# First tile's small-table lookups moved from indirect DMA to one-hot matmuls, with fields reordered by vocabulary and the layer-1 sum over d folded into the G product

A Trainium2 kernel in raw Bass, reviewed for correctness before it was run.

## The reference

~~~python
import numpy as np
import jax
import jax.numpy as jnp
def _softmax(x, axis=-1):
    return jax.nn.softmax(x, axis=axis)
def _gelu(x):
    return jax.nn.gelu(x, approximate=True)
def _silu(x):
    return jax.nn.silu(x)
def _sigmoid(x):
    return jax.nn.sigmoid(x)
def _layernorm(x, axis=-1, eps=1e-05):
    m = jnp.mean(x, axis=axis, keepdims=True)
    v = jnp.var(x, axis=axis, keepdims=True)
    return (x - m) / jnp.sqrt(v + eps)
def _scatter_add(tgt, idx, src, axis=0):
    return tgt.at[idx].add(src)
def _segment_sum(src, seg, n):
    return jax.ops.segment_sum(src, seg, n)
kernel_name = 'mk_dlrm_tower_d1_rec_r8_08083e'
def setup_inputs(seed: int=0):
    np.random.seed(seed)
    _w = jnp.asarray
    def _rec_inputs():
        import jax
        import jax.numpy as jnp
        _tk = jax.random.key(seed)
        dense_ctx = jax.random.normal(jax.random.fold_in(_tk, 190), (512, 16), jnp.float32)
        ids = jnp.stack([jax.random.randint(jax.random.fold_in(_tk, 200 + f), (512,), 0, v, jnp.int32) for f, v in enumerate([12500, 1000, 1000, 125000, 125000, 12500, 12500, 1250, 125000, 12500, 12500, 12500, 1250, 125000, 1250, 1000, 1000, 125000, 1000, 12500, 1000, 1250, 1250, 1000, 12500, 125000, 125000, 125000, 1250, 1000, 12500, 12500, 1000, 1000, 1250, 1250, 12500, 1000, 12500])], axis=1)
        tbl_0 = 0.05 * jax.random.normal(jax.random.fold_in(_tk, 500 + 0), (12500, 16), jnp.float32)
        tbl_1 = 0.05 * jax.random.normal(jax.random.fold_in(_tk, 500 + 1), (1000, 16), jnp.float32)
        tbl_2 = 0.05 * jax.random.normal(jax.random.fold_in(_tk, 500 + 2), (1000, 16), jnp.float32)
        tbl_3 = 0.05 * jax.random.normal(jax.random.fold_in(_tk, 500 + 3), (125000, 16), jnp.float32)
        tbl_4 = 0.05 * jax.random.normal(jax.random.fold_in(_tk, 500 + 4), (125000, 16), jnp.float32)
        tbl_5 = 0.05 * jax.random.normal(jax.random.fold_in(_tk, 500 + 5), (12500, 16), jnp.float32)
        tbl_6 = 0.05 * jax.random.normal(jax.random.fold_in(_tk, 500 + 6), (12500, 16), jnp.float32)
        tbl_7 = 0.05 * jax.random.normal(jax.random.fold_in(_tk, 500 + 7), (1250, 16), jnp.float32)
        tbl_8 = 0.05 * jax.random.normal(jax.random.fold_in(_tk, 500 + 8), (125000, 16), jnp.float32)
        tbl_9 = 0.05 * jax.random.normal(jax.random.fold_in(_tk, 500 + 9), (12500, 16), jnp.float32)
        tbl_10 = 0.05 * jax.random.normal(jax.random.fold_in(_tk, 500 + 10), (12500, 16), jnp.float32)
        tbl_11 = 0.05 * jax.random.normal(jax.random.fold_in(_tk, 500 + 11), (12500, 16), jnp.float32)
        tbl_12 = 0.05 * jax.random.normal(jax.random.fold_in(_tk, 500 + 12), (1250, 16), jnp.float32)
        tbl_13 = 0.05 * jax.random.normal(jax.random.fold_in(_tk, 500 + 13), (125000, 16), jnp.float32)
        tbl_14 = 0.05 * jax.random.normal(jax.random.fold_in(_tk, 500 + 14), (1250, 16), jnp.float32)
        tbl_15 = 0.05 * jax.random.normal(jax.random.fold_in(_tk, 500 + 15), (1000, 16), jnp.float32)
        tbl_16 = 0.05 * jax.random.normal(jax.random.fold_in(_tk, 500 + 16), (1000, 16), jnp.float32)
        tbl_17 = 0.05 * jax.random.normal(jax.random.fold_in(_tk, 500 + 17), (125000, 16), jnp.float32)
        tbl_18 = 0.05 * jax.random.normal(jax.random.fold_in(_tk, 500 + 18), (1000, 16), jnp.float32)
        tbl_19 = 0.05 * jax.random.normal(jax.random.fold_in(_tk, 500 + 19), (12500, 16), jnp.float32)
        tbl_20 = 0.05 * jax.random.normal(jax.random.fold_in(_tk, 500 + 20), (1000, 16), jnp.float32)
        tbl_21 = 0.05 * jax.random.normal(jax.random.fold_in(_tk, 500 + 21), (1250, 16), jnp.float32)
        tbl_22 = 0.05 * jax.random.normal(jax.random.fold_in(_tk, 500 + 22), (1250, 16), jnp.float32)
        tbl_23 = 0.05 * jax.random.normal(jax.random.fold_in(_tk, 500 + 23), (1000, 16), jnp.float32)
        tbl_24 = 0.05 * jax.random.normal(jax.random.fold_in(_tk, 500 + 24), (12500, 16), jnp.float32)
        tbl_25 = 0.05 * jax.random.normal(jax.random.fold_in(_tk, 500 + 25), (125000, 16), jnp.float32)
        tbl_26 = 0.05 * jax.random.normal(jax.random.fold_in(_tk, 500 + 26), (125000, 16), jnp.float32)
        tbl_27 = 0.05 * jax.random.normal(jax.random.fold_in(_tk, 500 + 27), (125000, 16), jnp.float32)
        tbl_28 = 0.05 * jax.random.normal(jax.random.fold_in(_tk, 500 + 28), (1250, 16), jnp.float32)
        tbl_29 = 0.05 * jax.random.normal(jax.random.fold_in(_tk, 500 + 29), (1000, 16), jnp.float32)
        tbl_30 = 0.05 * jax.random.normal(jax.random.fold_in(_tk, 500 + 30), (12500, 16), jnp.float32)
        tbl_31 = 0.05 * jax.random.normal(jax.random.fold_in(_tk, 500 + 31), (12500, 16), jnp.float32)
        tbl_32 = 0.05 * jax.random.normal(jax.random.fold_in(_tk, 500 + 32), (1000, 16), jnp.float32)
        tbl_33 = 0.05 * jax.random.normal(jax.random.fold_in(_tk, 500 + 33), (1000, 16), jnp.float32)
        tbl_34 = 0.05 * jax.random.normal(jax.random.fold_in(_tk, 500 + 34), (1250, 16), jnp.float32)
        tbl_35 = 0.05 * jax.random.normal(jax.random.fold_in(_tk, 500 + 35), (1250, 16), jnp.float32)
        tbl_36 = 0.05 * jax.random.normal(jax.random.fold_in(_tk, 500 + 36), (12500, 16), jnp.float32)
        tbl_37 = 0.05 * jax.random.normal(jax.random.fold_in(_tk, 500 + 37), (1000, 16), jnp.float32)
        tbl_38 = 0.05 * jax.random.normal(jax.random.fold_in(_tk, 500 + 38), (12500, 16), jnp.float32)
        _rk = jax.random.fold_in(_tk, 7)
        W_top1 = 0.0606339 * jax.random.normal(jax.random.fold_in(_tk, 801), (272, 512), jnp.float32)
        W_top2 = 0.0441942 * jax.random.normal(jax.random.fold_in(_tk, 802), (512, 256), jnp.float32)
        W_top3 = 0.0625 * jax.random.normal(jax.random.fold_in(_tk, 803), (256, 1), jnp.float32)
        b_top1 = jnp.zeros((512,), jnp.float32)
        b_top2 = jnp.zeros((256,), jnp.float32)
        return (dense_ctx, ids, tbl_0, tbl_1, tbl_2, tbl_3, tbl_4, tbl_5, tbl_6, tbl_7, tbl_8, tbl_9, tbl_10, tbl_11, tbl_12, tbl_13, tbl_14, tbl_15, tbl_16, tbl_17, tbl_18, tbl_19, tbl_20, tbl_21, tbl_22, tbl_23, tbl_24, tbl_25, tbl_26, tbl_27, tbl_28, tbl_29, tbl_30, tbl_31, tbl_32, tbl_33, tbl_34, tbl_35, tbl_36, tbl_37, tbl_38, W_top1, b_top1, W_top2, b_top2, W_top3)
    dense_ctx, ids, tbl_0, tbl_1, tbl_2, tbl_3, tbl_4, tbl_5, tbl_6, tbl_7, tbl_8, tbl_9, tbl_10, tbl_11, tbl_12, tbl_13, tbl_14, tbl_15, tbl_16, tbl_17, tbl_18, tbl_19, tbl_20, tbl_21, tbl_22, tbl_23, tbl_24, tbl_25, tbl_26, tbl_27, tbl_28, tbl_29, tbl_30, tbl_31, tbl_32, tbl_33, tbl_34, tbl_35, tbl_36, tbl_37, tbl_38, W_top1, b_top1, W_top2, b_top2, W_top3 = _rec_inputs()
    def _L0_rec_setup():
        import jax, jax.numpy as jnp
        import numpy as np
        B, M0, D = (256, 39, 16)
        CIN_SIZE = [128, 128]
        def _cin(inputs, weights):
            X0 = inputs
            Xi = inputs
            res = []
            for W in weights:
                mi = Xi.shape[1]
                z = jnp.einsum('bmd,bnd->bdmn', X0, Xi)
                z = z.reshape(z.shape[0], z.shape[1], M0 * mi)
                Xi = jnp.einsum('bdp,po->bod', z, W)
                res.append(Xi)
            res = jnp.concatenate(res, axis=1)
            return jnp.sum(res, axis=-1)
        key = jax.random.key(seed)
        k1, k2, k3 = jax.random.split(key, 3)
        inputs = jax.random.normal(k1, (B, M0, D), dtype=jnp.float32)
        W0 = jax.random.normal(k2, (M0 * M0, CIN_SIZE[0]), dtype=jnp.float32) * 0.05
        W1 = jax.random.normal(k3, (M0 * CIN_SIZE[0], CIN_SIZE[1]), dtype=jnp.float32) * 0.05
        return {'inputs': inputs, 'W0': W0, 'W1': W1}
    _L0_rec_all = _L0_rec_setup()
    _L0_rec_in = {k: v for k, v in _L0_rec_all.items() if k in ('W0', 'W1')}
    del _L0_rec_all
    return {'dense_ctx': dense_ctx, 'ids': ids, 'tbl_0': tbl_0, 'tbl_1': tbl_1, 'tbl_2': tbl_2, 'tbl_3': tbl_3, 'tbl_4': tbl_4, 'tbl_5': tbl_5, 'tbl_6': tbl_6, 'tbl_7': tbl_7, 'tbl_8': tbl_8, 'tbl_9': tbl_9, 'tbl_10': tbl_10, 'tbl_11': tbl_11, 'tbl_12': tbl_12, 'tbl_13': tbl_13, 'tbl_14': tbl_14, 'tbl_15': tbl_15, 'tbl_16': tbl_16, 'tbl_17': tbl_17, 'tbl_18': tbl_18, 'tbl_19': tbl_19, 'tbl_20': tbl_20, 'tbl_21': tbl_21, 'tbl_22': tbl_22, 'tbl_23': tbl_23, 'tbl_24': tbl_24, 'tbl_25': tbl_25, 'tbl_26': tbl_26, 'tbl_27': tbl_27, 'tbl_28': tbl_28, 'tbl_29': tbl_29, 'tbl_30': tbl_30, 'tbl_31': tbl_31, 'tbl_32': tbl_32, 'tbl_33': tbl_33, 'tbl_34': tbl_34, 'tbl_35': tbl_35, 'tbl_36': tbl_36, 'tbl_37': tbl_37, 'tbl_38': tbl_38, 'W_top1': W_top1, 'b_top1': b_top1, 'W_top2': W_top2, 'b_top2': b_top2, 'W_top3': W_top3, 'L0_rec_W0': _L0_rec_in['W0'], 'L0_rec_W1': _L0_rec_in['W1']}
def reference(dense_ctx, ids, tbl_0, tbl_1, tbl_2, tbl_3, tbl_4, tbl_5, tbl_6, tbl_7, tbl_8, tbl_9, tbl_10, tbl_11, tbl_12, tbl_13, tbl_14, tbl_15, tbl_16, tbl_17, tbl_18, tbl_19, tbl_20, tbl_21, tbl_22, tbl_23, tbl_24, tbl_25, tbl_26, tbl_27, tbl_28, tbl_29, tbl_30, tbl_31, tbl_32, tbl_33, tbl_34, tbl_35, tbl_36, tbl_37, tbl_38, W_top1, b_top1, W_top2, b_top2, W_top3, L0_rec_W0, L0_rec_W1):
    import jax
    import jax.numpy as jnp
    def _L0_rec_ref(inputs, W0, W1):
        import jax, jax.numpy as jnp
        import numpy as np
        B, M0, D = (256, 39, 16)
        CIN_SIZE = [128, 128]
        def _cin(inputs, weights):
            X0 = inputs
            Xi = inputs
            res = []
            for W in weights:
                mi = Xi.shape[1]
                z = jnp.einsum('bmd,bnd->bdmn', X0, Xi)
                z = z.reshape(z.shape[0], z.shape[1], M0 * mi)
                Xi = jnp.einsum('bdp,po->bod', z, W)
                res.append(Xi)
            res = jnp.concatenate(res, axis=1)
            return jnp.sum(res, axis=-1)
        return _cin(inputs, [W0, W1])
    e = jnp.stack([tbl_0[ids[:, 0]], tbl_1[ids[:, 1]], tbl_2[ids[:, 2]], tbl_3[ids[:, 3]], tbl_4[ids[:, 4]], tbl_5[ids[:, 5]], tbl_6[ids[:, 6]], tbl_7[ids[:, 7]], tbl_8[ids[:, 8]], tbl_9[ids[:, 9]], tbl_10[ids[:, 10]], tbl_11[ids[:, 11]], tbl_12[ids[:, 12]], tbl_13[ids[:, 13]], tbl_14[ids[:, 14]], tbl_15[ids[:, 15]], tbl_16[ids[:, 16]], tbl_17[ids[:, 17]], tbl_18[ids[:, 18]], tbl_19[ids[:, 19]], tbl_20[ids[:, 20]], tbl_21[ids[:, 21]], tbl_22[ids[:, 22]], tbl_23[ids[:, 23]], tbl_24[ids[:, 24]], tbl_25[ids[:, 25]], tbl_26[ids[:, 26]], tbl_27[ids[:, 27]], tbl_28[ids[:, 28]], tbl_29[ids[:, 29]], tbl_30[ids[:, 30]], tbl_31[ids[:, 31]], tbl_32[ids[:, 32]], tbl_33[ids[:, 33]], tbl_34[ids[:, 34]], tbl_35[ids[:, 35]], tbl_36[ids[:, 36]], tbl_37[ids[:, 37]], tbl_38[ids[:, 38]]], axis=1)
    z = _L0_rec_ref(e, L0_rec_W0, L0_rec_W1)
    z = z.reshape(z.shape[0], -1)
    h = jnp.concatenate([z, dense_ctx], axis=1)
    h = jnp.maximum(h @ W_top1 + b_top1, 0.0)
    h = jnp.maximum(h @ W_top2 + b_top2, 0.0)
    y = h @ W_top3
    return y
_drawn_inputs = setup_inputs
def setup_inputs(seed=0):
    import zlib
    import numpy as np
    out = dict(_drawn_inputs(seed))
    spreads = {'b_top1': (0.0, 0.1), 'b_top2': (0.0, 0.1)}
    factors = {'tbl_0': 4.942,
     'tbl_1': 5.101,
     'tbl_2': 4.864,
     'tbl_3': 4.873,
     'tbl_4': 5.143,
     'tbl_5': 4.903,
     'tbl_6': 5.067,
     'tbl_7': 4.871,
     'tbl_8': 5.047,
     'tbl_9': 4.518,
     'tbl_10': 5.315,
     'tbl_11': 5.006,
     'tbl_12': 4.722,
     'tbl_13': 4.46,
     'tbl_14': 4.842,
     'tbl_15': 4.922,
     'tbl_16': 5.229,
     'tbl_17': 4.786,
     'tbl_18': 5.01,
     'tbl_19': 5.135,
     'tbl_20': 5.068,
     'tbl_21': 4.809,
     'tbl_22': 4.665,
     'tbl_23': 5.066,
     'tbl_24': 4.719,
     'tbl_25': 4.984,
     'tbl_26': 5.107,
     'tbl_27': 5.217,
     'tbl_28': 4.994,
     'tbl_29': 4.974,
     'tbl_30': 4.624,
     'tbl_31': 4.531,
     'tbl_32': 5.21,
     'tbl_33': 4.817,
     'tbl_34': 5.193,
     'tbl_35': 4.868,
     'tbl_36': 4.767,
     'tbl_37': 5.013,
     'tbl_38': 5.348,
     'L0_rec_W1': 5.187}
    for name, (base, spread) in spreads.items():
        noise = np.random.default_rng([zlib.crc32(name.encode()), seed]).standard_normal(out[name].shape)
        drawn = base * np.exp(spread * noise) if base else spread * noise
        out[name] = jnp.asarray(drawn.astype(out[name].dtype))
    for name, factor in factors.items():
        out[name] = (out[name] * factor).astype(out[name].dtype)
    return out
~~~

## The kernel before

This version passed the check below.

~~~python
import numpy as np
import concourse.bass as bass
from concourse import mybir
from contextlib import ExitStack
FIELDS, DIM, BATCH, CIN = 39, 16, 512, 128
TILE = 128
TILES = BATCH // TILE
CHUNKS = 4
CB = TILE // CHUNKS
COLS = CB * DIM
SHIFTS = 3
KT = 7
ROWS = SHIFTS * FIELDS
LAST_ROWS = 2 * FIELDS
PERIODIC = ROWS + KT - 1
GB = 128 // DIM
GROUPS = CB // GB
CTX, H1, H2 = 16, 512, 256
H1T, H2T = H1 // 128, H2 // 128
def dlrm_tower(nc, tables, ids, ctx_t, w0_pq, w0_qp, w1, wt1, bt1, wt2, bt2, wt3, ident_c, diag_c, out):
    fp32, i32 = mybir.dt.float32, mybir.dt.int32
    ALU, ACT, AX = mybir.AluOpType, mybir.ActivationFunctionType, mybir.AxisListType
    ctx = ExitStack()
    with ctx:
        def sb(name, shape, dt=fp32):
            return ctx.enter_context(nc.sbuf_tensor(name, shape, dt))
        def sem(name):
            return ctx.enter_context(nc.semaphore(name))
        def sems(name, n):
            return [sem(f"{name}{i}") for i in range(n)]
        ids_sb = sb("ids_sb", [TILE, TILES, FIELDS], i32)
        emb = sb("emb", [TILE, TILES, FIELDS, DIM])
        emb_wrap = sb("emb_wrap", [TILE, PERIODIC, DIM])
        periodic = sb("periodic", [PERIODIC, CHUNKS, CB, DIM])
        left = sb("left", [ROWS, CHUNKS, CB, DIM])
        pairs = sb("pairs", [128, CHUNKS, KT, COLS])
        x1 = sb("x1", [CIN, 2, CB, DIM])
        x1_t = sb("x1_t", [128, 2, GROUPS, CIN])
        x0_diag = sb("x0_diag", [128, 2, GROUPS, FIELDS, GB])
        g_sb = sb("g_sb", [CIN, FIELDS, BATCH])
        w0_sb = sb("w0_sb", [ROWS, KT, CIN])
        wt3_sb = sb("wt3_sb", [128, H2T])
        bt1_sb = sb("bt1_sb", [128, H1T])
        bt2_sb = sb("bt2_sb", [128, H2T])
        ctx_sb = sb("ctx_sb", [CTX, BATCH])
        sum1 = sb("sum1", [CIN, BATCH])
        sum2 = sb("sum2", [CIN, BATCH])
        ident = sb("ident", [128, 128])
        diag = sb("diag", [128, GB])
        y_sb = sb("y_sb", [1, BATCH])
        spare = pairs[:, :, :, :].rearrange("p c k n -> p (c k n)")
        w1_sb = spare[:, 0:FIELDS * CIN].rearrange("p (m o) -> p m o", m=FIELDS)
        wt1_at = FIELDS * CIN
        wt1_sb = spare[:, wt1_at:wt1_at + 3 * H1].rearrange("p (k j) -> p k j", k=3)
        wt2_at = wt1_at + 3 * H1
        wt2_sb = spare[:, wt2_at:wt2_at + H1T * H2].rearrange("p (k j) -> p k j", k=H1T)
        h1, h2 = g_sb[:, 0:H1T, :], g_sb[:, H1T:H1T + H2T, :]
        w0_stage = g_sb[0:ROWS, 0:4, :].rearrange("p a b -> p (a b)")
        bank = [ctx.enter_context(nc.psum_tensor(f"bank{i}", [128, 512], fp32)) for i in range(8)]
        ps_in, ps_x1, ps_x1t, ps_x0t, ps_g = bank[0:2], bank[2:4], bank[4], bank[5], bank[6:8]
        s_ids = sem("s_ids")
        s_rows = sems("s_rows", TILES)
        s_gathered = sem("s_gathered")
        s_consts = sem("s_consts")
        s_w0 = sem("s_w0")
        s_w1, s_mlp = sem("s_w1"), sem("s_mlp")
        s_w0_sum = sem("s_w0_sum")
        s_wrap = sem("s_wrap")
        s_in_t = sems("s_in_t", 2)
        s_periodic = sems("s_periodic", 2)
        s_left = sems("s_left", CHUNKS)
        s_shift = sems("s_shift", CHUNKS)
        s_z = sems("s_z", CHUNKS)
        s_l1 = sems("s_l1", CHUNKS)
        s_x1 = sems("s_x1", 2)
        s_sum1 = sems("s_sum1", 2)
        s_xt = sem("s_xt")
        s_x1_t = sem("s_x1_t")
        s_diag = sem("s_diag")
        s_g = sems("s_g", 2)
        s_g_sb = sems("s_g_sb", 2)
        s_l2, s_sum2 = sem("s_l2"), sem("s_sum2")
        s_h1, s_h1_sb = sem("s_h1"), sem("s_h1_sb")
        s_h2, s_h2_sb = sem("s_h2"), sem("s_h2_sb")
        s_y, s_y_sb, s_out = sem("s_y"), sem("s_y_sb"), sem("s_out")
        block = ctx.enter_context(nc.Block())
        def before(t, c):
            return 2 * t + c // 2
        @block.sync
        def _(sp):
            sp.dma_start(ident[:, :], ident_c).then_inc(s_consts, 16)
            sp.dma_start(diag[:, :], diag_c).then_inc(s_consts, 16)
            half = KT * CIN
            sp.dma_start(w0_stage[:, 0:half], w0_pq).then_inc(s_w0, 16)
            sp.dma_start(w0_stage[:, half:2 * half], w0_qp).then_inc(s_w0, 16)
            def replicas(t, first):
                transposed = 2 if first else sp.to_reg(2 * t + 2)
                used = None if first else sp.to_reg(t)
                read = [None if first else sp.to_reg(CHUNKS * (t - 1) + c + 1) for c in range(CHUNKS)]
                for c in range(CHUNKS):
                    if c == 0:
                        for q in range(2):
                            sp.wait_ge(s_periodic[q], transposed)
                    if not first:
                        sp.wait_ge(s_xt, read[c])
                    for j in range(SHIFTS):
                        start = (FIELDS - KT * j) % FIELDS
                        sp.dma_start(left[j * FIELDS:(j + 1) * FIELDS, c, :, :],
                                     periodic[start:start + FIELDS, c, :, :]).then_inc(s_left[c], 16)
                    if not first:
                        sp.wait_ge(s_l1[c], used)
                    for k in range(1, KT):
                        sp.dma_start(pairs[0:ROWS, c, k, :],
                                     periodic[k:k + ROWS, c, :, :].rearrange("p b d -> p (b d)")).then_inc(s_shift[c], 16)
            replicas(0, True)
            with sp.Fori(1, TILES) as t:
                replicas(t, False)
            for c in range(CHUNKS):
                sp.wait_ge(s_l1[c], TILES)
            sp.dma_start(w1_sb, w1.rearrange("(m n) o -> n m o", n=CIN)).then_inc(s_w1, 16)
            sp.dma_start(wt1_sb[:, 0:2, :], wt1[0:2 * CIN, :].rearrange("(k p) j -> p k j", p=CIN)).then_inc(s_mlp, 16)
            sp.dma_start(wt1_sb[0:CTX, 2, :], wt1[2 * CIN:, :]).then_inc(s_mlp, 16)
            sp.dma_start(wt2_sb, wt2.rearrange("(k p) j -> p k j", p=128)).then_inc(s_mlp, 16)
            sp.dma_start(wt3_sb[:, :], wt3).then_inc(s_mlp, 16)
            sp.dma_start(bt1_sb[:, :], bt1).then_inc(s_mlp, 16)
            sp.dma_start(bt2_sb[:, :], bt2).then_inc(s_mlp, 16)
            sp.dma_start(ctx_sb[:, :], ctx_t).then_inc(s_mlp, 16)
            sp.wait_ge(s_y_sb, 1)
            sp.dma_start(out.rearrange("b o -> o b"), y_sb[:, :]).then_inc(s_out, 16)
            sp.wait_ge(s_out, 16)
        @block.gpsimd
        def _(pool):
            pool.dma_start(ids_sb[:, :, :], ids.rearrange("(t p) f -> p t f", p=TILE)).then_inc(s_ids, 16)
            pool.wait_ge(s_ids, 16)
            for t in range(TILES):
                for f in range(FIELDS):
                    pool.indirect_dma_start(
                        out=emb[:, t, f, :], out_offset=None, in_=tables[f],
                        in_offset=bass.IndirectOffsetOnAxis(ap=ids_sb[:, t, f:f + 1], axis=0),
                    ).then_inc(s_rows[t], 16)
                    if t >= 1 and f == 3:
                        pool.wait_ge(s_rows[t - 1], 16 * FIELDS)
                        pool.sem_inc(s_gathered, 1)
            pool.wait_ge(s_rows[TILES - 1], 16 * FIELDS)
            pool.sem_inc(s_gathered, 1)
        @block.vector
        def _(dve):
            def wrap(t, first):
                if first:
                    dve.wait_ge(s_rows[0], 16 * FIELDS)
                else:
                    dve.wait_ge(s_gathered, t + 1)
                    for q in range(2):
                        dve.wait_ge(s_in_t[q], 2 * t)
                src = emb[:, bass.ds(t, 1), :, :].rearrange("p a f d -> p (a f) d")
                for r in range(0, PERIODIC, FIELDS):
                    n = min(FIELDS, PERIODIC - r)
                    nc.vector.tensor_copy(emb_wrap[:, r:r + n, :], src[:, 0:n, :]).then_inc(s_wrap, 1)
            def products(t, c, first):
                dve.wait_ge(s_left[c], 16 * SHIFTS * (t + 1))
                if not first:
                    dve.wait_ge(s_l1[c], t)
                a = left[:, c, :, :].rearrange("p b d -> p (b d)")
                b = periodic[0:ROWS, c, :, :].rearrange("p b d -> p (b d)")
                nc.vector.tensor_tensor(pairs[0:ROWS, c, 0, :], a, b, ALU.mult).then_inc(s_z[c], 1)
                dve.wait_ge(s_shift[c], 16 * (KT - 1) * (t + 1))
                for k in range(1, KT):
                    z = pairs[0:ROWS, c, k, :]
                    nc.vector.tensor_tensor(z, z, a, ALU.mult).then_inc(s_z[c], 1)
            def diagonal(t, c, first):
                n = CHUNKS * t + c
                dve.wait_ge(s_xt, n + 1)
                if not first or c >= 2:
                    for q in range(2):
                        dve.wait_ge(s_g[q], 2 * (n - 1))
                src = ps_x0t[:, 0:GROUPS * FIELDS].rearrange("p (g m) -> p g m", g=GROUPS)
                nc.vector.tensor_tensor(
                    x0_diag[:, c % 2, :, :, :],
                    src[:, :, :, None].broadcast_to([128, GROUPS, FIELDS, GB]),
                    diag[:, None, None, :].broadcast_to([128, GROUPS, FIELDS, GB]), ALU.mult).then_inc(s_diag, 1)
            def sum_d(t, c):
                dve.wait_ge(s_x1[c % 2], before(t, c) + 1)
                nc.vector.tensor_reduce(sum1[:, bass.ds(t * TILE + c * CB, CB)], x1[:, c % 2, :, :], axis=AX.X,
                                        op=ALU.add).then_inc(s_sum1[c % 2], 1)
            dve.wait_ge(s_w0, 32)
            half = KT * CIN
            nc.vector.tensor_tensor(w0_sb[:, :, :].rearrange("p k o -> p (k o)"), w0_stage[:, 0:half],
                                    w0_stage[:, half:2 * half], ALU.add).then_inc(s_w0_sum, 1)
            dve.wait_ge(s_consts, 32)
            wrap(0, True)
            def tile(t, first=False, last=False):
                products(t, 0, first)
                products(t, 1, first)
                sum_d(t, 0)
                diagonal(t, 0, first)
                products(t, 2, first)
                products(t, 3, first)
                sum_d(t, 1)
                if not last:
                    wrap(t + 1, False)
                diagonal(t, 1, first)
                sum_d(t, 2)
                diagonal(t, 2, first)
                sum_d(t, 3)
                diagonal(t, 3, first)
            tile(0, first=True)
            with dve.Fori(1, TILES - 1) as t:
                tile(t)
            tile(TILES - 1, last=True)
        @block.scalar
        def _(act):
            def periodic_copy(t, q, first):
                act.wait_ge(s_in_t[q % 2], 2 * t + q // 2 + 1)
                if q == 0 and not first:
                    for c in range(CHUNKS):
                        act.wait_ge(s_left[c], 16 * SHIFTS * t)
                        act.wait_ge(s_shift[c], 16 * (KT - 1) * t)
                        act.wait_ge(s_z[c], KT * (t - 1) + 1)
                dst = periodic[:, :, :, 4 * q:4 * q + 4].rearrange("p c b d -> p d (c b)")
                src = ps_in[q % 2][0:PERIODIC, :].rearrange("p (d b) -> p d b", d=4)
                nc.scalar.copy(dst, src).then_inc(s_periodic[q % 2], 1)
            def x1_copy(t, c, first):
                s, n = c % 2, CHUNKS * t + c
                act.wait_ge(s_l1[c], t + 1)
                if not first or c >= 2:
                    act.wait_ge(s_sum1[s], before(t, c))
                    act.wait_ge(s_xt, n - 1)
                nc.scalar.copy(x1[:, s, :, :].rearrange("p b d -> p (b d)"), ps_x1[s][:, :]).then_inc(s_x1[s], 1)
            def x1_t_copy(t, c, first):
                n = CHUNKS * t + c
                act.wait_ge(s_xt, n + 1)
                if not first or c >= 2:
                    for q in range(2):
                        act.wait_ge(s_g[q], 2 * (n - 1))
                nc.scalar.copy(x1_t[:, c % 2, :, :].rearrange("p g n -> p (g n)"), ps_x1t[:, :]).then_inc(s_x1_t, 1)
            def g_copy(t, c):
                for g in range(GROUPS):
                    act.wait_ge(s_g[g % 2], 2 * (CHUNKS * t + c) + g // 2 + 1)
                    col = t * TILE + c * CB + g * GB
                    nc.scalar.copy(g_sb[:, :, bass.ds(col, GB)],
                                   ps_g[g % 2][:, 0:FIELDS * GB].rearrange("p (m b) -> p m b", b=GB)
                                   ).then_inc(s_g_sb[g % 2], 1)
            for q in range(4):
                periodic_copy(0, q, True)
            act.wait_ge(s_w0_sum, 1)
            def tile(t, first=False, last=False):
                x1_copy(t, 0, first)
                x1_copy(t, 1, first)
                x1_t_copy(t, 0, first)
                x1_copy(t, 2, first)
                x1_t_copy(t, 1, first)
                g_copy(t, 0)
                if not last:
                    for q in range(4):
                        periodic_copy(t + 1, q, False)
                x1_copy(t, 3, first)
                x1_t_copy(t, 2, first)
                g_copy(t, 1)
                x1_t_copy(t, 3, first)
                g_copy(t, 2)
                g_copy(t, 3)
            tile(0, first=True)
            with act.Fori(1, TILES - 1) as t:
                tile(t)
            tile(TILES - 1, last=True)
            act.wait_ge(s_l2, 1)
            nc.scalar.copy(sum2[:, :], bank[0][:, :]).then_inc(s_sum2, 1)
            for j in range(H1T):
                act.wait_ge(s_h1, j + 1)
                nc.scalar.activation(h1[:, j, :], bank[2 + j][:, :], ACT.Relu,
                                     bias=bt1_sb[:, j:j + 1]).then_inc(s_h1_sb, 1)
            for j in range(H2T):
                act.wait_ge(s_h2, j + 1)
                nc.scalar.activation(h2[:, j, :], bank[6 + j][:, :], ACT.Relu,
                                     bias=bt2_sb[:, j:j + 1]).then_inc(s_h2_sb, 1)
            act.wait_ge(s_y, 1)
            nc.scalar.copy(y_sb[:, :], bank[0][0:1, :]).then_inc(s_y_sb, 1)
        @block.tensor
        def _(pe):
            def inputs_t(t, first):
                pe.wait_ge(s_wrap, 4 * (t + 1))
                for q in range(4):
                    if not first or q >= 2:
                        pe.wait_ge(s_periodic[q % 2], 2 * t + q // 2)
                    for i in range(4):
                        last = nc.tensor.transpose(ps_in[q % 2][0:PERIODIC, i * TILE:(i + 1) * TILE],
                                                   emb_wrap[:, :, 4 * q + i], ident[:, :])
                    last.then_inc(s_in_t[q % 2], 1)
            def layer1(t, c, first):
                s = c % 2
                if not first or c >= 2:
                    pe.wait_ge(s_x1[s], before(t, c))
                for k in range(KT):
                    rows = ROWS if k < KT - 1 else LAST_ROWS
                    pe.wait_ge(s_z[c], KT * t + k + 1)
                    last = nc.tensor.matmul(ps_x1[s][:, :], w0_sb[0:rows, k, :], pairs[0:rows, c, k, :],
                                            start=k == 0, stop=k == KT - 1)
                last.then_inc(s_l1[c], 1)
            def chunk_t(t, c, first):
                n = CHUNKS * t + c
                pe.wait_ge(s_x1[c % 2], before(t, c) + 1)
                if not first or c >= 1:
                    pe.wait_ge(s_x1_t, n)
                    pe.wait_ge(s_diag, n)
                for g in range(GROUPS):
                    rows = slice(g * GB, (g + 1) * GB)
                    nc.tensor.transpose(ps_x1t[:, g * CIN:(g + 1) * CIN],
                                        x1[:, c % 2, rows, :].rearrange("p b d -> p (b d)"), ident[:, :])
                for g in range(GROUPS):
                    rows = slice(g * GB, (g + 1) * GB)
                    last = nc.tensor.transpose(ps_x0t[:, g * FIELDS:(g + 1) * FIELDS],
                                               left[0:FIELDS, c, rows, :].rearrange("p b d -> p (b d)"),
                                               ident[0:FIELDS, 0:FIELDS])
                last.then_inc(s_xt, 1)
            def g_products(t, c, first):
                n = CHUNKS * t + c
                pe.wait_ge(s_x1_t, n + 1)
                pe.wait_ge(s_diag, n + 1)
                for g in range(GROUPS):
                    if not first or c >= 1 or g >= 2:
                        pe.wait_ge(s_g_sb[g % 2], 2 * n + g // 2)
                    nc.tensor.matmul(ps_g[g % 2][:, 0:FIELDS * GB], x1_t[:, c % 2, g, :],
                                     x0_diag[:, c % 2, g, :, :].rearrange("p m b -> p (m b)"),
                                     start=True, stop=True).then_inc(s_g[g % 2], 1)
            pe.wait_ge(s_consts, 32)
            inputs_t(0, True)
            pe.wait_ge(s_w0_sum, 1)
            def tile(t, first=False, last=False):
                layer1(t, 0, first)
                layer1(t, 1, first)
                chunk_t(t, 0, first)
                layer1(t, 2, first)
                chunk_t(t, 1, first)
                g_products(t, 0, first)
                if not last:
                    inputs_t(t + 1, False)
                layer1(t, 3, first)
                chunk_t(t, 2, first)
                g_products(t, 1, first)
                chunk_t(t, 3, first)
                g_products(t, 2, first)
                g_products(t, 3, first)
            tile(0, first=True)
            with pe.Fori(1, TILES - 1) as t:
                tile(t)
            tile(TILES - 1, last=True)
            pe.wait_ge(s_w1, 16)
            for q in range(2):
                pe.wait_ge(s_g_sb[q], 2 * CHUNKS * TILES)
            for m in range(FIELDS):
                last = nc.tensor.matmul(bank[0][:, :], w1_sb[:, m, :], g_sb[:, m, :],
                                        start=m == 0, stop=m == FIELDS - 1)
            last.then_inc(s_l2, 1)
            pe.wait_ge(s_mlp, 16 * 7)
            for s in range(2):
                pe.wait_ge(s_sum1[s], 2 * TILES)
            for j in range(H1T):
                cols = slice(j * 128, (j + 1) * 128)
                nc.tensor.matmul(bank[2 + j][:, :], wt1_sb[:, 0, cols], sum1[:, :], start=True, stop=False)
                nc.tensor.matmul(bank[2 + j][:, :], wt1_sb[0:CTX, 2, cols], ctx_sb[:, :], start=False, stop=False)
            pe.wait_ge(s_sum2, 1)
            for j in range(H1T):
                cols = slice(j * 128, (j + 1) * 128)
                nc.tensor.matmul(bank[2 + j][:, :], wt1_sb[:, 1, cols], sum2[:, :], start=False, stop=True).then_inc(s_h1, 1)
            for j in range(H2T):
                for k in range(H1T):
                    if j == 0:
                        pe.wait_ge(s_h1_sb, k + 1)
                    last = nc.tensor.matmul(bank[6 + j][:, :], wt2_sb[:, k, j * 128:(j + 1) * 128], h1[:, k, :],
                                            start=k == 0, stop=k == H1T - 1)
                last.then_inc(s_h2, 1)
            for j in range(H2T):
                pe.wait_ge(s_h2_sb, j + 1)
                last = nc.tensor.matmul(bank[0][0:1, :], wt3_sb[:, j:j + 1], h2[:, j, :], start=j == 0, stop=j == H2T - 1)
            last.then_inc(s_y, 1)
def kernel(**inputs):
    import concourse.bacc as bacc
    from concourse.bass_utils import run_bass_kernel_spmd
    a = {k: np.ascontiguousarray(v) for k, v in inputs.items()}
    j, n, k = np.meshgrid(np.arange(SHIFTS), np.arange(FIELDS), np.arange(KT), indexing="ij")
    p, q = (n - KT * j) % FIELDS, (n + k) % FIELDS
    w0 = a["L0_rec_W0"]
    w0_pq = w0[p * FIELDS + q].reshape(ROWS, KT * CIN)
    w0_qp = np.where((p != q)[..., None], w0[q * FIELDS + p], np.float32(0)).reshape(ROWS, KT * CIN)
    arrays = {f"tbl_{f}": a[f"tbl_{f}"] for f in range(FIELDS)}
    arrays |= {
        "ids": a["ids"], "ctx_t": np.ascontiguousarray(a["dense_ctx"].T), "w0_pq": w0_pq, "w0_qp": w0_qp,
        "w1": a["L0_rec_W1"], "wt1": a["W_top1"], "bt1": np.ascontiguousarray(a["b_top1"].reshape(H1T, 128).T),
        "wt2": a["W_top2"], "bt2": np.ascontiguousarray(a["b_top2"].reshape(H2T, 128).T),
        "wt3": np.ascontiguousarray(a["W_top3"].reshape(H2T, 128).T),
        "ident_c": np.eye(128, dtype=np.float32),
        "diag_c": (np.arange(128)[:, None] // DIM == np.arange(GB)).astype(np.float32),
    }
    nc = bacc.Bacc("TRN2", target_bir_lowering=False, num_devices=1)
    aps = {name: nc.dram_tensor(name, x.shape, mybir.dt.from_np(x.dtype), kind="ExternalInput").ap()
           for name, x in arrays.items()}
    out = nc.dram_tensor("out", (BATCH, 1), mybir.dt.float32, kind="ExternalOutput").ap()
    tables = [aps.pop(f"tbl_{f}") for f in range(FIELDS)]
    dlrm_tower(nc, tables, out=out, **aps)
    r = run_bass_kernel_spmd(nc, [arrays], core_ids=[0])
    return r.results[0]["out"]
~~~

## The change

The first batch tile waits on 39 indirect gathers before anything else can start, so the 19 fields with 1000- or 1250-row tables are looked up on the TensorEngine instead. The small tables are loaded whole, split into three bf16 parts that sum back to the fp32 value, and selected by one-hot matrices built from fp16 ids; a VectorE reduce adds the parts into `emb`. Fields are sorted by vocabulary so the small ones come first, and W0, W1, ids and tables are permuted to match. Separately, a constant 40th column block in `x0_diag` makes the G matmul yield the layer-1 sum over d, which removes `sum_d` and lets VectorE run `products(t, 2)` earlier.

~~~diff
--- before.py
+++ after.py
@@ -15,11 +15,23 @@
 PERIODIC = ROWS + KT - 1
 GB = 128 // DIM
 GROUPS = CB // GB
 CTX, H1, H2 = 16, 512, 256
+VOCAB = [12500, 1000, 1000, 125000, 125000, 12500, 12500, 1250, 125000, 12500, 12500, 12500, 1250, 125000, 1250, 1000,
+         1000, 125000, 1000, 12500, 1000, 1250, 1250, 1000, 12500, 125000, 125000, 125000, 1250, 1000, 12500, 12500,
+         1000, 1000, 1250, 1250, 12500, 1000, 12500]
+SMALL_ROWS = 125
+SMALL_VOCABS = (1000, 1250)
+ORDER = sorted(range(FIELDS), key=lambda f: VOCAB[f])
+OF_VOCAB = [VOCAB.count(v) for v in SMALL_VOCABS]
+SMALL = sum(OF_VOCAB)
+ROWS_EACH = [v // SMALL_ROWS for v in SMALL_VOCABS]
+TABLE_ROWS = sum(n * r for n, r in zip(OF_VOCAB, ROWS_EACH))
+PARTS = 3
+SMALL_BANKS = [(0, 10), (10, SMALL)]
 H1T, H2T = H1 // 128, H2 // 128
-def dlrm_tower(nc, tables, ids, ctx_t, w0_pq, w0_qp, w1, wt1, bt1, wt2, bt2, wt3, ident_c, diag_c, out):
-    fp32, i32 = mybir.dt.float32, mybir.dt.int32
+def dlrm_tower(nc, tables, ids, small_ids, small_tables, row_ids, ctx_t, w0_pq, w0_qp, w1, wt1, bt1, wt2, bt2, wt3, ident_c, diag_c, out):
+    fp32, i32, bf16, fp16 = mybir.dt.float32, mybir.dt.int32, mybir.dt.bfloat16, mybir.dt.float16
     ALU, ACT, AX = mybir.AluOpType, mybir.ActivationFunctionType, mybir.AxisListType
     ctx = ExitStack()
     with ctx:
         def sb(name, shape, dt=fp32):
@@ -35,16 +47,16 @@
         left = sb("left", [ROWS, CHUNKS, CB, DIM])
         pairs = sb("pairs", [128, CHUNKS, KT, COLS])
         x1 = sb("x1", [CIN, 2, CB, DIM])
         x1_t = sb("x1_t", [128, 2, GROUPS, CIN])
-        x0_diag = sb("x0_diag", [128, 2, GROUPS, FIELDS, GB])
-        g_sb = sb("g_sb", [CIN, FIELDS, BATCH])
+        x0_diag = sb("x0_diag", [128, 2, GROUPS, FIELDS + 1, GB])
+        g_sb = sb("g_sb", [CIN, FIELDS + 1, BATCH])
         w0_sb = sb("w0_sb", [ROWS, KT, CIN])
         wt3_sb = sb("wt3_sb", [128, H2T])
         bt1_sb = sb("bt1_sb", [128, H1T])
         bt2_sb = sb("bt2_sb", [128, H2T])
         ctx_sb = sb("ctx_sb", [CTX, BATCH])
-        sum1 = sb("sum1", [CIN, BATCH])
+        sum1 = g_sb[:, FIELDS, :]
         sum2 = sb("sum2", [CIN, BATCH])
         ident = sb("ident", [128, 128])
         diag = sb("diag", [128, GB])
         y_sb = sb("y_sb", [1, BATCH])
@@ -54,12 +66,32 @@
         wt1_sb = spare[:, wt1_at:wt1_at + 3 * H1].rearrange("p (k j) -> p k j", k=3)
         wt2_at = wt1_at + 3 * H1
         wt2_sb = spare[:, wt2_at:wt2_at + H1T * H2].rearrange("p (k j) -> p k j", k=H1T)
         h1, h2 = g_sb[:, 0:H1T, :], g_sb[:, H1T:H1T + H2T, :]
-        w0_stage = g_sb[0:ROWS, 0:4, :].rearrange("p a b -> p (a b)")
+        stage = g_sb[:, :, :].rearrange("p m b -> p (m b)")
+        w0_stage = stage[0:ROWS, 0:2 * KT * CIN]
+        at = 2 * KT * CIN
+        table = stage[:, at:at + TABLE_ROWS * DIM].rearrange("p (r d) -> p r d", d=DIM)
+        at += TABLE_ROWS * DIM
+        rest = stage[:, at:at + TABLE_ROWS * DIM].rearrange("p (r d) -> p r d", d=DIM)
+        at += TABLE_ROWS * DIM
+        parts = stage[:, at:at + TABLE_ROWS * DIM * PARTS // 2].bitcast(bf16).rearrange("p (r n d) -> p r n d", n=PARTS, d=DIM)
+        at += TABLE_ROWS * DIM * PARTS // 2
+        ids_all = stage[:, at:at + SMALL * TILE].bitcast(i32)
+        at += SMALL * TILE
+        ids_16 = stage[:, at:at + SMALL * TILE // 2].bitcast(fp16)
+        one_hot = spare[:, 0:TABLE_ROWS * TILE // 2].bitcast(bf16).rearrange("p (r b) -> p r b", b=TILE)
+        row_of = sb("row_of", [128, len(SMALL_VOCABS), max(ROWS_EACH)])
         bank = [ctx.enter_context(nc.psum_tensor(f"bank{i}", [128, 512], fp32)) for i in range(8)]
         ps_in, ps_x1, ps_x1t, ps_x0t, ps_g = bank[0:2], bank[2:4], bank[4], bank[5], bank[6:8]
         s_ids = sem("s_ids")
+        s_small_ids, s_tables = sem("s_small_ids"), sem("s_tables")
+        s_ids_16 = sem("s_ids_16")
+        s_parts = sem("s_parts")
+        s_one_hot = sems("s_one_hot", len(SMALL_VOCABS))
+        s_picked = sems("s_picked", 2)
+        s_small = sem("s_small")
+        s_ones = sem("s_ones")
         s_rows = sems("s_rows", TILES)
         s_gathered = sem("s_gathered")
         s_consts = sem("s_consts")
         s_w0 = sem("s_w0")
@@ -72,9 +104,8 @@
         s_shift = sems("s_shift", CHUNKS)
         s_z = sems("s_z", CHUNKS)
         s_l1 = sems("s_l1", CHUNKS)
         s_x1 = sems("s_x1", 2)
-        s_sum1 = sems("s_sum1", 2)
         s_xt = sem("s_xt")
         s_x1_t = sem("s_x1_t")
         s_diag = sem("s_diag")
         s_g = sems("s_g", 2)
@@ -85,10 +116,16 @@
         s_y, s_y_sb, s_out = sem("s_y"), sem("s_y_sb"), sem("s_out")
         block = ctx.enter_context(nc.Block())
         def before(t, c):
             return 2 * t + c // 2
+        def gathered_from(t):
+            return SMALL if t == 0 else 0
         @block.sync
         def _(sp):
+            sp.dma_start(ids_sb[:, :, :], ids.rearrange("(t p) f -> p t f", p=TILE)).then_inc(s_ids, 16)
+            sp.dma_start(table, small_tables.rearrange("p (r d) -> p r d", d=DIM)).then_inc(s_tables, 16)
+            sp.dma_start(ids_all, small_ids.broadcast_to([128, SMALL * TILE])).then_inc(s_small_ids, 16)
+            sp.dma_start(row_of[:, :, :], row_ids).then_inc(s_small_ids, 16)
             sp.dma_start(ident[:, :], ident_c).then_inc(s_consts, 16)
             sp.dma_start(diag[:, :], diag_c).then_inc(s_consts, 16)
             half = KT * CIN
             sp.dma_start(w0_stage[:, 0:half], w0_pq).then_inc(s_w0, 16)
@@ -129,28 +166,28 @@
             sp.dma_start(out.rearrange("b o -> o b"), y_sb[:, :]).then_inc(s_out, 16)
             sp.wait_ge(s_out, 16)
         @block.gpsimd
         def _(pool):
-            pool.dma_start(ids_sb[:, :, :], ids.rearrange("(t p) f -> p t f", p=TILE)).then_inc(s_ids, 16)
             pool.wait_ge(s_ids, 16)
             for t in range(TILES):
-                for f in range(FIELDS):
+                for f in range(gathered_from(t), FIELDS):
                     pool.indirect_dma_start(
                         out=emb[:, t, f, :], out_offset=None, in_=tables[f],
                         in_offset=bass.IndirectOffsetOnAxis(ap=ids_sb[:, t, f:f + 1], axis=0),
                     ).then_inc(s_rows[t], 16)
-                    if t >= 1 and f == 3:
+                    if t >= 2 and f == 3:
                         pool.wait_ge(s_rows[t - 1], 16 * FIELDS)
                         pool.sem_inc(s_gathered, 1)
             pool.wait_ge(s_rows[TILES - 1], 16 * FIELDS)
             pool.sem_inc(s_gathered, 1)
         @block.vector
         def _(dve):
             def wrap(t, first):
                 if first:
-                    dve.wait_ge(s_rows[0], 16 * FIELDS)
+                    dve.wait_ge(s_rows[0], 16 * (FIELDS - SMALL))
+                    dve.wait_ge(s_small, 2)
                 else:
-                    dve.wait_ge(s_gathered, t + 1)
+                    dve.wait_ge(s_gathered, t)
                     for q in range(2):
                         dve.wait_ge(s_in_t[q], 2 * t)
                 src = emb[:, bass.ds(t, 1), :, :].rearrange("p a f d -> p (a f) d")
                 for r in range(0, PERIODIC, FIELDS):
@@ -174,35 +211,53 @@
                     for q in range(2):
                         dve.wait_ge(s_g[q], 2 * (n - 1))
                 src = ps_x0t[:, 0:GROUPS * FIELDS].rearrange("p (g m) -> p g m", g=GROUPS)
                 nc.vector.tensor_tensor(
-                    x0_diag[:, c % 2, :, :, :],
+                    x0_diag[:, c % 2, :, 0:FIELDS, :],
                     src[:, :, :, None].broadcast_to([128, GROUPS, FIELDS, GB]),
                     diag[:, None, None, :].broadcast_to([128, GROUPS, FIELDS, GB]), ALU.mult).then_inc(s_diag, 1)
-            def sum_d(t, c):
-                dve.wait_ge(s_x1[c % 2], before(t, c) + 1)
-                nc.vector.tensor_reduce(sum1[:, bass.ds(t * TILE + c * CB, CB)], x1[:, c % 2, :, :], axis=AX.X,
-                                        op=ALU.add).then_inc(s_sum1[c % 2], 1)
+            dve.wait_ge(s_small_ids, 32)
+            nc.vector.tensor_copy(ids_16, ids_all).then_inc(s_ids_16, 1)
+            dve.wait_ge(s_ids_16, 1)
+            row, field = 0, 0
+            for v, (fields, rows) in enumerate(zip(OF_VOCAB, ROWS_EACH)):
+                for r in range(rows):
+                    dst = one_hot[:, row + r:row + r + (fields - 1) * rows + 1:rows, :]
+                    src = ids_16[:, field * TILE:(field + fields) * TILE].rearrange("p (f b) -> p f b", b=TILE)
+                    nc.vector.tensor_scalar(dst, src, row_of[:, v, r:r + 1], None, ALU.is_equal).then_inc(s_one_hot[v], 1)
+                row += fields * rows
+                field += fields
+                if v == 0:
+                    dve.wait_ge(s_parts, 1)
+                    nc.vector.tensor_tensor(rest, table, parts[:, :, 0, :], ALU.subtract).then_inc(s_parts, 1)
+                    dve.wait_ge(s_parts, 3)
+                    nc.vector.tensor_tensor(parts[:, :, 2, :], rest, parts[:, :, 1, :], ALU.subtract).then_inc(s_parts, 1)
             dve.wait_ge(s_w0, 32)
             half = KT * CIN
             nc.vector.tensor_tensor(w0_sb[:, :, :].rearrange("p k o -> p (k o)"), w0_stage[:, 0:half],
                                     w0_stage[:, half:2 * half], ALU.add).then_inc(s_w0_sum, 1)
             dve.wait_ge(s_consts, 32)
+            for s in range(2):
+                nc.vector.tensor_copy(x0_diag[:, s, :, FIELDS, :],
+                                      diag[:, None, :].broadcast_to([128, GROUPS, GB])).then_inc(s_ones, 1)
+            for q in range(2):
+                dve.wait_ge(s_picked[q], 1)
+                f0, f1 = SMALL_BANKS[q]
+                nc.vector.tensor_reduce(
+                    emb[:, 0, f0:f1, :],
+                    ps_in[q][:, 0:(f1 - f0) * PARTS * DIM].rearrange("p (f n d) -> p f d n", n=PARTS, d=DIM),
+                    axis=AX.X, op=ALU.add).then_inc(s_small, 1)
             wrap(0, True)
             def tile(t, first=False, last=False):
                 products(t, 0, first)
                 products(t, 1, first)
-                sum_d(t, 0)
+                products(t, 2, first)
                 diagonal(t, 0, first)
-                products(t, 2, first)
                 products(t, 3, first)
-                sum_d(t, 1)
                 if not last:
                     wrap(t + 1, False)
                 diagonal(t, 1, first)
-                sum_d(t, 2)
                 diagonal(t, 2, first)
-                sum_d(t, 3)
                 diagonal(t, 3, first)
             tile(0, first=True)
             with dve.Fori(1, TILES - 1) as t:
                 tile(t)
@@ -222,9 +277,8 @@
             def x1_copy(t, c, first):
                 s, n = c % 2, CHUNKS * t + c
                 act.wait_ge(s_l1[c], t + 1)
                 if not first or c >= 2:
-                    act.wait_ge(s_sum1[s], before(t, c))
                     act.wait_ge(s_xt, n - 1)
                 nc.scalar.copy(x1[:, s, :, :].rearrange("p b d -> p (b d)"), ps_x1[s][:, :]).then_inc(s_x1[s], 1)
             def x1_t_copy(t, c, first):
                 n = CHUNKS * t + c
@@ -237,10 +291,14 @@
                 for g in range(GROUPS):
                     act.wait_ge(s_g[g % 2], 2 * (CHUNKS * t + c) + g // 2 + 1)
                     col = t * TILE + c * CB + g * GB
                     nc.scalar.copy(g_sb[:, :, bass.ds(col, GB)],
-                                   ps_g[g % 2][:, 0:FIELDS * GB].rearrange("p (m b) -> p m b", b=GB)
+                                   ps_g[g % 2][:, 0:(FIELDS + 1) * GB].rearrange("p (m b) -> p m b", b=GB)
                                    ).then_inc(s_g_sb[g % 2], 1)
+            act.wait_ge(s_tables, 16)
+            nc.scalar.copy(parts[:, :, 0, :], table).then_inc(s_parts, 1)
+            act.wait_ge(s_parts, 2)
+            nc.scalar.copy(parts[:, :, 1, :], rest).then_inc(s_parts, 1)
             for q in range(4):
                 periodic_copy(0, q, True)
             act.wait_ge(s_w0_sum, 1)
             def tile(t, first=False, last=False):
@@ -318,14 +376,30 @@
                 pe.wait_ge(s_diag, n + 1)
                 for g in range(GROUPS):
                     if not first or c >= 1 or g >= 2:
                         pe.wait_ge(s_g_sb[g % 2], 2 * n + g // 2)
-                    nc.tensor.matmul(ps_g[g % 2][:, 0:FIELDS * GB], x1_t[:, c % 2, g, :],
+                    nc.tensor.matmul(ps_g[g % 2][:, 0:(FIELDS + 1) * GB], x1_t[:, c % 2, g, :],
                                      x0_diag[:, c % 2, g, :, :].rearrange("p m b -> p (m b)"),
                                      start=True, stop=True).then_inc(s_g[g % 2], 1)
+            pe.wait_ge(s_parts, 4)
+            row, f = 0, 0
+            for v, (fields, rows) in enumerate(zip(OF_VOCAB, ROWS_EACH)):
+                pe.wait_ge(s_one_hot[v], rows)
+                for f in range(f, f + fields):
+                    q = int(f >= SMALL_BANKS[1][0])
+                    at = (f - SMALL_BANKS[q][0]) * PARTS * DIM
+                    for r in range(rows):
+                        last = nc.tensor.matmul(ps_in[q][:, at:at + PARTS * DIM], one_hot[:, row + r, :],
+                                                parts[:, row + r, :, :].rearrange("p n d -> p (n d)"),
+                                                start=r == 0, stop=r == rows - 1)
+                    row += rows
+                    if f + 1 == SMALL_BANKS[q][1]:
+                        last.then_inc(s_picked[q], 1)
+                f += 1
             pe.wait_ge(s_consts, 32)
             inputs_t(0, True)
             pe.wait_ge(s_w0_sum, 1)
+            pe.wait_ge(s_ones, 2)
             def tile(t, first=False, last=False):
                 layer1(t, 0, first)
                 layer1(t, 1, first)
                 chunk_t(t, 0, first)
@@ -351,13 +425,11 @@
                 last = nc.tensor.matmul(bank[0][:, :], w1_sb[:, m, :], g_sb[:, m, :],
                                         start=m == 0, stop=m == FIELDS - 1)
             last.then_inc(s_l2, 1)
             pe.wait_ge(s_mlp, 16 * 7)
-            for s in range(2):
-                pe.wait_ge(s_sum1[s], 2 * TILES)
             for j in range(H1T):
                 cols = slice(j * 128, (j + 1) * 128)
-                nc.tensor.matmul(bank[2 + j][:, :], wt1_sb[:, 0, cols], sum1[:, :], start=True, stop=False)
+                nc.tensor.matmul(bank[2 + j][:, :], wt1_sb[:, 0, cols], sum1, start=True, stop=False)
                 nc.tensor.matmul(bank[2 + j][:, :], wt1_sb[0:CTX, 2, cols], ctx_sb[:, :], start=False, stop=False)
             pe.wait_ge(s_sum2, 1)
             for j in range(H1T):
                 cols = slice(j * 128, (j + 1) * 128)
@@ -376,17 +448,27 @@
 def kernel(**inputs):
     import concourse.bacc as bacc
     from concourse.bass_utils import run_bass_kernel_spmd
     a = {k: np.ascontiguousarray(v) for k, v in inputs.items()}
+    order = np.array(ORDER)
+    small = [a[f"tbl_{f}"].reshape(SMALL_ROWS, -1) for f in ORDER[:SMALL]]
+    small_tables = np.zeros((128, TABLE_ROWS * DIM), np.float32)
+    small_tables[:SMALL_ROWS] = np.concatenate(small, axis=1)
+    r = np.arange(max(ROWS_EACH))
+    row_ids = np.stack([np.arange(128)[:, None] * n + r for n in ROWS_EACH], axis=1).astype(np.float32)
     j, n, k = np.meshgrid(np.arange(SHIFTS), np.arange(FIELDS), np.arange(KT), indexing="ij")
     p, q = (n - KT * j) % FIELDS, (n + k) % FIELDS
     w0 = a["L0_rec_W0"]
+    p, q = order[p], order[q]
     w0_pq = w0[p * FIELDS + q].reshape(ROWS, KT * CIN)
     w0_qp = np.where((p != q)[..., None], w0[q * FIELDS + p], np.float32(0)).reshape(ROWS, KT * CIN)
     arrays = {f"tbl_{f}": a[f"tbl_{f}"] for f in range(FIELDS)}
+    w1 = a["L0_rec_W1"].reshape(FIELDS, CIN, CIN)[order].reshape(FIELDS * CIN, CIN)
+    ids = np.ascontiguousarray(a["ids"][:, order])
     arrays |= {
-        "ids": a["ids"], "ctx_t": np.ascontiguousarray(a["dense_ctx"].T), "w0_pq": w0_pq, "w0_qp": w0_qp,
-        "w1": a["L0_rec_W1"], "wt1": a["W_top1"], "bt1": np.ascontiguousarray(a["b_top1"].reshape(H1T, 128).T),
+        "ids": ids, "small_ids": np.ascontiguousarray(ids[:TILE, :SMALL].T).reshape(1, -1),
+        "small_tables": small_tables, "row_ids": row_ids, "ctx_t": np.ascontiguousarray(a["dense_ctx"].T), "w0_pq": w0_pq, "w0_qp": w0_qp,
+        "w1": w1, "wt1": a["W_top1"], "bt1": np.ascontiguousarray(a["b_top1"].reshape(H1T, 128).T),
         "wt2": a["W_top2"], "bt2": np.ascontiguousarray(a["b_top2"].reshape(H2T, 128).T),
         "wt3": np.ascontiguousarray(a["W_top3"].reshape(H2T, 128).T),
         "ident_c": np.eye(128, dtype=np.float32),
         "diag_c": (np.arange(128)[:, None] // DIM == np.arange(GB)).astype(np.float32),
@@ -394,8 +476,8 @@
     nc = bacc.Bacc("TRN2", target_bir_lowering=False, num_devices=1)
     aps = {name: nc.dram_tensor(name, x.shape, mybir.dt.from_np(x.dtype), kind="ExternalInput").ap()
            for name, x in arrays.items()}
     out = nc.dram_tensor("out", (BATCH, 1), mybir.dt.float32, kind="ExternalOutput").ap()
-    tables = [aps.pop(f"tbl_{f}") for f in range(FIELDS)]
+    tables = [aps.pop(f"tbl_{f}") for f in ORDER]
     dlrm_tower(nc, tables, out=out, **aps)
     r = run_bass_kernel_spmd(nc, [arrays], core_ids=[0])
     return r.results[0]["out"]
~~~

## The check

The check is the build for the chip, then a run in the instruction-level simulator with its race detector on. The run must end, and the outputs must be finite and agree with the reference within bounds. The ways it can end:

A. it passes
B. a data race: two accesses to the same memory (SBUF, PSUM or DRAM) that nothing orders, a PSUM bank conflict among them
C. a semaphore race: a wait that different increments can meet, or an increment or clear that is not ordered with a wait and can change what the wait sees
D. deadlock or hang: instructions wait on each other for ever, whether the build finds the cycle, the simulator stops, or the run times out
E. NaN or inf turns up in an output or on the way
F. wrong values: finite, but they differ from the reference by more than the check allows
G. a read of memory that was never written or still holds another tile's data, or an access out of bounds
H. the build refuses the kernel: no space, an operand or instruction that the hardware rules do not allow, or a check of the builder such as low-precision accumulation
I. the chip stops the program with an error

## The review, before the run

**Aliased staging in `g_sb` (most at risk).** A row holds 40·512 = 20480 words. The layout is w0 0–1792, `table` to 4480, `rest` to 7168, `parts` to 11200, `ids_all` to 13632 and `ids_16` to 14848, so it fits without overlap.
- The first overwrite is `g_copy(0, 0)` on ScalarE, after `s_g`, which follows the PE picks in program order.
- PE waits `s_parts` 4 and the full `s_one_hot` counts, which closes the readers of `rest` and `ids_16`. ScalarE's `s_parts` 2 wait covers VectorE's read of `table`.
- `s_w0_sum` closes `w0_stage`. VectorE's own `s_ids_16` wait closes `ids_all`.

**`one_hot` in `pairs`.** It needs 168·64 = 10752 of 14336 words. The next writers are the SP shift DMAs and `products`. Both come after `s_periodic`, hence after `inputs_t(0)`, which follows the picks on PE.
- PE reads rows 0–87 while VectorE writes rows 88–167, so these are disjoint.

**`ps_in`.** Bank 0 holds 10·48 = 480 columns and bank 1 holds 432.
- Each field's group opens with `start=r == 0` and closes before the next opens. Clearing the bank's bits leaves finished columns intact, as the Trainium skill's PSUM page states.
- The reduce waits for `s_picked[q]`, and after `s_picked[0]` PE is in the other bank. The transposes wait for `s_wrap`, behind `dve.wait_ge(s_small, 2)`.

**Semaphore counts.**
- `s_parts` goes ACT 1, DVE 2, ACT 3, DVE 4. Each step waits for the one before, so no wait is ambiguous.
- `s_one_hot` receives 8 and 10, matching `rows`.
- `s_rows[0]` receives 20·16 = 320 = 16·(39−19).
- `s_gathered` now rises at t=2, t=3 and the end. It counts tiles 1, 2 and 3, matching `wait_ge(s_gathered, t)`.
- `s_small_ids` is waited at 32, the full count of its two DMAs.
- `s_picked[0]` fires at f=9 and `s_picked[1]` at f=18. The `f += 1` makes the second range 11–18.

**Deadlock.** VectorE issues all one-hots and parts before it waits for `s_picked`. PE needs only those. ScalarE needs only the tables and `rest`.
- Moving `products(t, 2)` before `diagonal(t, 0)` is safe. It waits on SP replicas, which wait only on `s_xt`, `s_l1` and `s_periodic` events from the previous tile. PE's `layer1(t, 2)` precedes `chunk_t(t, 1)`, the first PE user of that diagonal.

**Removal of `s_sum1`.** The only remaining reader of `x1` is `chunk_t`, and `s_xt >= n - 1` covers chunk n−2 in that slot. `sum1` is `g_sb[:, 39, :]`. The full `s_g_sb` waits precede its matmul, and `h1`/`h2` use only rows 0–5.

**Uninitialised reads.** `small_tables` is zero-filled to 128 partitions. Every `one_hot` row is written, and ids for p ≥ 125 start at 1000 or 1250, so they never match. `s_ones` orders the 40th `x0_diag` block before PE reads it.

**Indices.** `reshape(125, -1)` puts table row p·rows+r at partition p, and `row_of` agrees. The strided slice writes 11 fields at step 8, then 8 fields at step 10. W0 uses `order[p]`, `order[q]`, W1 uses `[order]`, and `tables` uses `ORDER`, so all are consistent.

**Shapes and space.** The new `diagonal` output has three free dimensions, which suits a three-dimensional pattern. The G product is 320 columns. SBUF comes to about 203 KB against 208 KiB usable.

**Numerics.** fp16 holds integers up to 1249 exactly. Three bf16 parts carry 24 bits, a one-hot matmul only adds zeros, and the fp32 reduce restores the value.

**Least trusted.** The view operations come first: `.bitcast(bf16)` on sliced access patterns with a change of element size, the stepped slice on `one_hot`, and the DRAM `broadcast_to` feeding `ids_all`. Their sizes work out (8064, 2432 and 21504 elements), and nothing shown forbids them. The shared `g_sb` staging comes second.

A 86%, B 4%, C 1%, D 2%, E 1%, F 2%, G 1%, H 3%, I 0%.

Forecast: A.

## The result

The version passed the check.

## Why

The pass is the only run of this version, and no part was run alone. The orderings below are read from the code.

**Staging inside `g_sb`.** A row has 40·512 = 20480 words. The regions end at 1792, 4480, 7168, 11200, 13632 and 14848, so they do not overlap, and `sum1` begins at 19968.
- The first write over them is `g_copy(0, 0)` on ScalarE, which waits for `s_g`. PE raises `s_g` after its picks in program order.
- Before the picks of each vocabulary, PE has waited `pe.wait_ge(s_parts, 4)` and `pe.wait_ge(s_one_hot[v], rows)`. That puts the last reads of `rest` and `ids_16` before the overwrite.
- ScalarE's own `act.wait_ge(s_w0_sum, 1)` covers `w0_stage`.
- Without the `s_parts` 4 wait, PE could read a third part not yet written (not run).

**The split into parts.** `s_parts` climbs through ScalarE 1, VectorE 2, ScalarE 3, VectorE 4. Each step waits for the one before, so no value can be met by two different increments.

**`one_hot` inside `pairs`.** It takes 10752 of 14336 words. The shift DMAs wait for `s_periodic`, which follows `s_in_t` from `inputs_t(0, True)`. That call stands after the picks on PE. VectorE's `products` wait for `s_left`, which lies behind the same chain.

**PSUM.** The picks use 480 and 432 columns of `ps_in[0]` and `ps_in[1]`. Each field's group finishes before the next opens in that bank. The Trainium skill's PSUM page says an opening matmul clears the bank's written bits and not its data, so finished columns survive. The reduce of bank q waits for `s_picked[q]`. The transposes that refill the banks wait for `s_wrap`, which follows `dve.wait_ge(s_small, 2)`.

**`emb` for tile 0.** The reduces write fields 0–18 and the gathers write fields 19–38. `wrap(0, True)` waits for both: 16·20 = 320 on `s_rows[0]` and 2 on `s_small`. The `s_small` wait also orders VectorE's read of its own writes.

**Gather counts.** `if t >= 2 and f == 3` and the closing increment raise `s_gathered` to 3, for tiles 1 to 3. `wrap(t)` asks for t.
- Keeping the old `t >= 1` would make the pool queue wait for 624 on `s_rows[0]`, which reaches 320: a hang (not run).
- Keeping `t + 1` in `wrap` would ask for 4 at tile 3, where only 3 arrive (not run).

**The removed sum.** `x0_diag[:, s, :, FIELDS, :]` is written once per slot, and `pe.wait_ge(s_ones, 2)` orders it before the G products. `diagonal` now writes only `0:FIELDS`, so the block survives. `x1` is now read only by `chunk_t`, so `act.wait_ge(s_xt, n - 1)` is enough for slot reuse.

**Values.** Table row p·rows+r sits at partition p, and `row_of` holds the same number. Ids up to 1249 are exact in fp16. Partitions 125–127 hold row numbers from 1000 or 1250 upward, which no id reaches, and their table rows are zeros. The permutation `order` reaches ids, tables, W0 (both field indices of its rows) and W1. Leaving it out of W1 would have given finite wrong values (not run).

The evidence does not give the output error margin, nor whether the change saves time.

## On a chip

A simulator pass leaves the chip's timing open: the SBUF page of the Trainium skill says VectorE in a 2-port mode keeps GpSimd from writing DMA descriptors, and the one-hot `tensor_scalar` calls can run beside the pool queue's gathers. That is a matter of speed, since the code orders the results with `s_rows[0]` and, for later tiles, `s_gathered`. No chip run is shown, so the numerics on silicon are also open.

## The review in hindsight

The forecast was A and the version passed. Two steps decided it. The staging layout was laid out in words and each region's last reader was tied to a wait ahead of `g_copy(0, 0)`. The changed counts were also redone with numbers: `s_rows[0]` at 320, `s_gathered` at 3, and `s_parts` step by step.

One gap is real but harmless. The review did not say that the reduces and the tile-0 gathers write different fields of `emb` (0–18 and 19–38), nor that `dve.wait_ge(s_small, 2)` orders VectorE's read of its own reduce output. It cited that wait only for the transposes into `ps_in`. Both points can be read from `SMALL_BANKS`, `gathered_from` and `wrap`.

The view operations it trusted least built and ran, as its element counts suggested.

## What to carry to other kernels

When scratch data is staged inside a buffer used later, write down each region's word range and name the wait that puts its last reader before the first overwrite. When part of a stream of DMAs is removed, recompute every total that waited on it, on the producer's side as well as the consumer's. When a consumer of a rotating buffer is removed, list the remaining readers and check that the surviving wait covers them. A permutation of an input axis must be followed into every weight indexed by that axis.
